# Two cross-attention layers, each followed by a top-two mixture of experts

A Trainium2 kernel in Tile, and a series of changes to it. Each change is traced through the code, then its result is given.

Layer 0 splits its scaled queries and keys into three BF16 parts, spreads the nine part products over 72 contraction rows of `q9` and `k9`, and adds two mask rows and three row-maximum rows. Layer 1 is causal attention in units of four heads, pipelined over k in `attention1`. After each attention, `route` ranks tokens per expert and scatters rows to DRAM by index, and `experts` walks 39 tiles with register-held expert numbers. Generators in `side` are advanced one step per `tick()`, which interleaves preparation, routing and loading with the main loops. PE, Activation, DVE and SP issue in code order under `manual_schedule`, Pool is reordered freely, and tracked tile accesses with slot releases order the engines.

## The inputs

The reference program's inputs, by name, type and shape:

~~~text
x: float32 [8, 256, 128]
ctx_1024: float32 [8, 256, 128]
mask_Bx16xS2_ik1: int32 [8, 16, 256]
L0_xattn_Wq: float32 [128, 128]
L0_xattn_bq: float32 [128]
L0_xattn_Wk: float32 [128, 128]
L0_xattn_bk: float32 [128]
L0_xattn_Wv: float32 [128, 128]
L0_xattn_bv: float32 [128]
L0_ffn_W_router: float32 [128, 8]
L0_ffn_b_router: float32 [8]
L0_ffn_W1: float32 [8, 128, 512]
L0_ffn_b1: float32 [8, 512]
L0_ffn_W2: float32 [8, 512, 128]
L0_ffn_b2: float32 [8, 128]
L1_xattn_w_q: float32 [1024, 128]
L1_xattn_w_k: float32 [1024, 128]
L1_xattn_w_v: float32 [1024, 128]
L1_xattn_w_o: float32 [128, 1024]
L1_ffn_W_gate: float32 [128, 8]
L1_ffn_Wg: float32 [8, 128, 352]
L1_ffn_Wu: float32 [8, 128, 352]
L1_ffn_Wd: float32 [8, 352, 128]
~~~

## The kernel

This version passes the check below.

~~~python
import math
from contextlib import ExitStack
import concourse.bass as bass
import concourse.tile as tile
from concourse import mybir
from concourse.bass import ts
from concourse.masks import make_identity
from concourse._compat import with_exitstack
F32 = mybir.dt.float32
I32 = mybir.dt.int32
BF16 = mybir.dt.bfloat16
AF = mybir.ActivationFunctionType
ALU = mybir.AluOpType
AX = mybir.AxisListType
P = 128
B = 8
S = 256
QT = S // P
D = 128
H = 16
DK0 = 8
DK1 = 64
E = 8
FF0 = 512
FF1 = 352
G = 512
GT = G // P
NG = B * S // G
T = B * S
NT = T // P
NJ = (2 * T + E * (P - 1)) // P
ROW = D + 2
XT = T + P
NX = E * XT + E * P
NEG = -1.0e9
HUGE = 1.0e30
HH = H // 2
NS = QT * HH
LAG = 15
NC = H * DK1 // P
NU = NC // 2
NPART = 3
R_MASK = NPART * NPART * DK0
R_MAX = R_MASK + 2
R_ALL = R_MAX + NPART
VP = 32
EPS = 1e-5
CH0 = [(c * P, P) for c in range(FF0 // P)]
CH1 = [(c, min(P, FF1 - c)) for c in range(0, FF1, P)]
@with_exitstack
def kernel_body(
    ctx: ExitStack,
    tc: tile.TileContext,
    x: bass.AP,
    ctxT: bass.AP,
    hash_k: bass.AP,
    hash_q: bass.AP,
    wq0: bass.AP,
    wk0: bass.AP,
    bq0: bass.AP,
    bk0: bass.AP,
    wv0: bass.AP,
    bv0: bass.AP,
    wr0: bass.AP,
    br0: bass.AP,
    w1: bass.AP,
    b1: bass.AP,
    w2: bass.AP,
    b2: bass.AP,
    wq1: bass.AP,
    wk1: bass.AP,
    wv1: bass.AP,
    wo1: bass.AP,
    wr1: bass.AP,
    wg: bass.AP,
    wu: bass.AP,
    wd: bass.AP,
    out: bass.AP,
):
    nc = tc.nc
    cst = ctx.enter_context(tc.tile_pool(name="cst", bufs=1))
    kv = ctx.enter_context(tc.tile_pool(name="kv", bufs=2))
    wk = ctx.enter_context(tc.tile_pool(name="wk", bufs=2))
    sm = ctx.enter_context(tc.tile_pool(name="sm", bufs=2))
    dp = ctx.enter_context(tc.tile_pool(name="dp", bufs=3, space=bass.MemoryType.DRAM))
    dr = ctx.enter_context(tc.tile_pool(name="dr", bufs=1, space=bass.MemoryType.DRAM))
    ps = ctx.enter_context(tc.tile_pool(name="ps", bufs=2, space=bass.MemoryType.PSUM))
    ET = mybir.EngineType
    ctx.enter_context(tc.manual_schedule(engines={ET.PE, ET.Activation, ET.DVE, ET.SP}))
    def bank(tag, name, dt=F32):
        return ps.tile([P, 512 * 4 // mybir.dt.size(dt)], dt, tag=tag, name=name, bufs=1 if tag in ("pv", "y") else 2)
    writes = {}
    def after(dma, key):
        for w in writes.get(key, ()):
            tc.add_manual_dep(
                dma.ins, w.ins.name,
                mybir.DependencyInfo(mybir.DependencyClass.Sync, mybir.DependencyReason.DATA),
                reason="rows by index",
            )
        return dma
    def free(key, dma):
        tc.declare_no_dep(dma.ins, group=key, reason="disjoint rows")
        tc.add_to_no_dep_group(key, dma.ins)
        writes.setdefault(key, []).append(dma)
    side = []
    def tick():
        for g in list(side):
            if next(g, side) is side:
                side.remove(g)
    def drain():
        while side:
            tick()
    def load(shape, src, name, dt=F32, pool=cst, tag=None, bufs=None, eng=nc.sync):
        t = pool.tile(shape, dt, tag=tag or name, name=name, bufs=bufs)
        eng.dma_start(out=t, in_=src)
        return t
    xb = [cst.tile([P, QT, D], F32, tag=f"x{b}", name=f"x{b}") for b in range(B)]
    xt = [xb[i // QT][:, i % QT, :] for i in range(NT)]
    ct = [cst.tile([P, S], F32, tag=f"c{b}", name=f"c{b}") for b in range(B)]
    def load_x(b):
        nc.sync.dma_start(out=xb[b], in_=x[ts(b, S), :].rearrange("(t p) d -> p t d", p=P))
    def load_c(b):
        nc.sync.dma_start(out=ct[b], in_=ctxT[:, ts(b, S)])
    brow = wk.tile([1, 2, D], F32, tag="xnT4", name="brow", bufs=1)
    with nc.allow_non_contiguous_dma(reason="two rows of biases, once"):
        for i, src in enumerate((bq0, bk0)):
            nc.scalar.dma_start(
                out=brow[:, i, :].rearrange("o (d g j) -> o d g j", d=DK0, g=4),
                in_=src.rearrange("(o j z) g -> o z g j", o=1, z=32)[:, :DK0],
            )
    load_x(0)
    wq0_pad = load([P, 4, P], wq0, "wq0p", pool=wk, tag="g2", bufs=5)
    load_c(0)
    wk0_pad = load([P, 4, P], wk0, "wk0p", pool=wk, tag="g2", bufs=5)
    mask_sb = load([P, S], hash_k.rearrange("b (h s) -> (b h) s", s=S), "mask", dt=I32, pool=wk, tag="ns", bufs=4)
    load_x(1)
    load_c(1)
    wv0_sb = load([P, D], wv0, "wv0")
    bv0_sb = load([P, D], bv0.to_broadcast([P, D]), "bv0")
    load_x(2)
    load_c(2)
    wr0_sb = cst.tile([P, E], F32, tag="wr0", name="wr0")
    br0_sb = cst.tile([P, E], F32, tag="br0", name="br0")
    b2_sb = cst.tile([E, D], F32, tag="b2", name="b2")
    wr1_sb = cst.tile([P, E], F32, tag="wr1", name="wr1")
    w2_sb = cst.tile([P, E, len(CH0), D], F32, tag="w2", name="w2")
    wq1_sb = cst.tile([P, H * DK1], F32, tag="wq1", name="wq1")
    wk1_sb = cst.tile([P, H * DK1], F32, tag="wk1", name="wk1")
    wv1_sb = cst.tile([P, H * DK1], F32, tag="wv1", name="wv1")
    wo1_sb = cst.tile([P, NC, D], F32, tag="wo1", name="wo1")
    wa0 = dr.tile([E, D, FF0 + len(CH0)], F32, tag="wa0", name="wa0")
    wa1 = dr.tile([E, D, 2 * FF1], F32, tag="wa1", name="wa1")
    def put(out, in_):
        return lambda: nc.sync.dma_start(out=out, in_=in_)
    w1s = [put(wa0[e, :, :FF0], w1[e]) for e in range(E)]
    w2s = [put(w2_sb[:, e], w2[e].rearrange("(c p) d -> p c d", p=P)) for e in range(E)]
    w1s += [
        put(t[:, ts(c, 512)], src[:, ts(c, 512)])
        for c in range(2) for t, src in ((wk1_sb, wk1), (wv1_sb, wv1), (wq1_sb, wq1))
    ]
    w1s.append(put(wo1_sb, wo1.rearrange("(c p) d -> p c d", p=P)))
    later = [put(wr0_sb, wr0), put(br0_sb, br0.to_broadcast([P, E])), put(b2_sb, b2), put(wr1_sb, wr1)]
    for b in range(3, B):
        later += [lambda b=b: load_x(b), lambda b=b: load_c(b)] + w1s[:3] + w2s[:1]
        del w1s[:3], w2s[:1]
    later += w2s + w1s
    def load_packed():
        for e in range(E):
            for i, src in enumerate((wg, wu)):
                nc.sync.dma_start(out=wa1[e, :, i * FF1 : (i + 1) * FF1], in_=src[e])
                yield
    def load_later():
        for f in later:
            f()
            yield
            yield
        with nc.allow_non_contiguous_dma(reason="rows of four biases, once"):
            nc.sync.dma_start(out=wa0[:, :, FF0:], in_=b1.rearrange("p (e c) -> e p c", e=E))
        yield
        b2q = cst.tile([E, NPART, D], BF16, tag="b2q", name="b2q")
        b2r = wk.tile([E, D], F32, tag="xT", name="b2r", bufs=3)
        nc.vector.tensor_copy(b2q[:, 0, :], b2_sb)
        nc.vector.tensor_tensor(b2r, b2_sb, b2q[:, 0, :], ALU.subtract)
        nc.vector.tensor_copy(b2q[:, 1, :], b2r)
        nc.vector.tensor_tensor(b2q[:, 2, :], b2r, b2q[:, 1, :], ALU.subtract)
        yield
        for i in range(NPART):
            nc.sync.dma_start(out=b2p[i : i + 1, :], in_=b2q[:, i, :])
        for i in range(2):
            yield
            t = wk.tile([P, E, ROW], I32, tag="rows", name=f"blank{i}")
            nc.gpsimd.memset(t, 0)
            nc.gpsimd.iota(t[:, :, D : D + 1], pattern=[[P, E]], base=2 * T + i * E * P, channel_multiplier=1)
            yield
            yield
            for to in ((xs[0][E * XT :, :], xs[1][E * XT :, :]), (blank,))[i]:
                nc.sync.dma_start(out=to.rearrange("(k p) w -> p k w", p=P), in_=t.bitcast(F32))
    ident = cst.tile([P, P], F32, tag="ident", name="ident")
    make_identity(nc, ident)
    one = cst.tile([1, 1], F32, tag="one", name="one")
    nc.gpsimd.memset(one, 1.0)
    mhalf = cst.tile([P, GT], F32, tag="mhalf", name="mhalf")
    nc.gpsimd.memset(mhalf, -0.5)
    minus1 = cst.tile([P, GT], F32, tag="minus1", name="minus1")
    nc.gpsimd.memset(minus1, -1.0)
    ident_b = cst.tile([P, P], BF16, tag="identb", name="identb")
    nc.vector.tensor_copy(ident_b, ident)
    wq0_sb = cst.tile([P, D], F32, tag="wq0", name="wq0")
    wk0_sb = cst.tile([P, D], F32, tag="wk0", name="wk0")
    b2p = cst.tile([NPART, E * D], BF16, tag="b2p", name="b2p")
    xs = [dr.tile([NX, ROW], F32, tag=f"xs{l}", name=f"xs{l}") for l in range(2)]
    ys = [dr.tile([2 * T + 2 * E * P, D], F32, tag=f"ys{l}", name=f"ys{l}") for l in range(2)]
    blank = dr.tile([E * P, ROW], F32, tag="blank", name="blank")
    q9s, k9s, v0s = [], [], []
    for i in range(3):
        q9s.append(kv.tile([P, H, S], BF16, tag="q9", name=f"q9_{i}", bufs=3))
        k9s.append(kv.tile([P, H, S], BF16, tag="k9", name=f"k9_{i}", bufs=3))
    for i in range(4):
        v0s.append(kv.tile([P, QT, H, VP], F32, tag="v1", name=f"v0_{i}", bufs=4))
    ones = cst.tile([P, P], BF16, tag="ones", name="ones")
    upper = cst.tile([P, P], BF16, tag="upper", name="upper")
    dest = cst.tile([P, NT, 2], I32, tag="dest", name="dest")
    tile_no = cst.tile([P, 1], F32, tag="tno", name="tno")
    full = cst.tile([P, E, NT], F32, tag="full", name="full")
    upto = cst.tile([P, E, E], F32, tag="upto", name="upto")
    tri = cst.tile([P, S], F32, tag="tri", name="tri")
    rev = cst.tile([P, GT, E], F32, tag="rev", name="rev")
    taken = [cst.tile([P, NT + 1, E], F32, tag=f"tk{l}", name=f"tk{l}") for l in range(2)]
    minus = cst.tile([H, S], BF16, tag="minus", name="minus")
    nc.gpsimd.memset(minus, -1.0)
    def for_maxima(i):
        for r in range(R_MAX, R_ALL):
            nc.sync.dma_start(out=k9s[i][r : r + 1, :, :], in_=minus)
    def buffers(i):
        nc.gpsimd.memset(v0s[i], 0.0)
        nc.gpsimd.memset(v0s[i][:, :, :, DK0 : DK0 + 1], 1.0)
    def constants():
        nc.gpsimd.memset(v0s[3], 0.0)
        nc.gpsimd.memset(v0s[3][:, :, :, DK0 : DK0 + 1], 1.0)
        nc.gpsimd.memset(ones, 1.0)
        nc.gpsimd.affine_select(
            out=upper, in_=ones, pattern=[[1, P]], compare_op=ALU.is_gt, fill=0.0,
            base=0, channel_multiplier=-1,
        )
        nc.gpsimd.iota(dest, pattern=[[2 * P, NT], [P, 2]], base=0, channel_multiplier=1)
        nc.gpsimd.iota(tile_no, pattern=[[0, 1]], base=0, channel_multiplier=1, allow_small_or_imprecise_dtypes=True)
        nc.gpsimd.iota(
            full, pattern=[[XT, E], [P, NT]], base=0, channel_multiplier=0, allow_small_or_imprecise_dtypes=True
        )
        yield
        nc.gpsimd.memset(upto, 1.0)
        nc.gpsimd.affine_select(
            out=upto, in_=upto, pattern=[[1, E], [-1, E]], compare_op=ALU.is_ge, fill=0.0,
            base=0, channel_multiplier=0,
        )
        nc.gpsimd.memset(tri, 0.0)
        nc.gpsimd.affine_select(
            out=tri[:, P:], in_=tri[:, P:], pattern=[[-1, P]], compare_op=ALU.is_ge,
            fill=-HUGE, base=0, channel_multiplier=1,
        )
        for e in range(E):
            nc.gpsimd.memset(rev[:, :, e : e + 1], float(E - e))
        for l in range(2):
            nc.gpsimd.tensor_copy(taken[l][:, 0, :], full[:, :, 0])
        yield
    def norm_T(tiles, name, rows=None):
        n = len(tiles)
        mv = sm.tile([P, GT, 2], F32, tag="mv", name=f"mv{name}", bufs=3)
        for i, t in enumerate(tiles):
            st = sm.tile([P, 6], F32, tag="bn", name=f"st{name}_{i}", bufs=3)
            nc.vector.bn_stats(out=st, in_=t)
            nc.vector.bn_aggr(out=mv[:, i, :], in_=st)
            if i == 1 and n > 2:
                yield
        ve = sm.tile([P, GT], F32, tag="ve", name=f"ve{name}", bufs=3)
        nc.vector.tensor_scalar(ve[:, :n], mv[:, :n, 1], EPS, None, ALU.add)
        rs = sm.tile([P, GT], F32, tag="rs", name=f"rs{name}", bufs=3)
        nc.gpsimd.tensor_tensor(rs[:, :n], ve[:, :n], mhalf[:, :n], ALU.pow)
        yield
        yield
        xns = []
        for i, t in enumerate(tiles):
            if rows is None:
                xn = sm.tile([P, D], F32, tag="xn", name=f"xn{name}_{i}", bufs=4)
                to = xn
            else:
                xn = rows[:, i, 0, :D]
                to, t = rows[:, i, :, :D], t.unsqueeze(1).to_broadcast([P, 2, D])
            nc.vector.tensor_scalar(to, t, mv[:, i, 0:1], rs[:, i : i + 1], ALU.subtract, ALU.mult)
            xns.append(xn)
            if i == 1 and n > 2:
                yield
        yield
        pt = bank("pt", f"np{name}")
        for i, xn in enumerate(xns):
            nc.tensor.transpose(pt[:, ts(i, P)], xn, ident)
        xnT = wk.tile([P, n * P], F32, tag=f"xnT{n}", name=f"xnT{name}", bufs=2 if n == QT else 1)
        nc.scalar.copy(xnT, pt[:, : n * P])
        yield
        return xnT
    c0 = [{} for _ in range(B)]
    def prep0(b):
        q9, k9, v = q9s[b % 3], k9s[b % 3], v0s[b % 4]
        xnT = yield from norm_T(xt[b * QT : (b + 1) * QT], f"a{b}")
        pq = bank("pt", f"pq0_{b}")
        nc.tensor.matmul(pq[:, :S], lhsT=wq0_sb, rhs=xnT, start=True, stop=True)
        nc.tensor.matmul(pq[:, S:], lhsT=wk0_sb, rhs=ct[b], start=True, stop=True)
        f = wk.tile([P, 2, S], F32, tag="g2", name=f"qk{b}", bufs=5)
        nc.scalar.activation(f[:, 0, :], pq[:, :S], AF.Identity, bias=bqk[:, 0:1], scale=1.0 / math.sqrt(DK0))
        nc.scalar.activation(f[:, 1, :], pq[:, S:], AF.Identity, bias=bqk[:, 1:2])
        yield
        part = wk.tile([P, NPART, 2, S], BF16, tag="pT", name=f"part{b}")
        rest = wk.tile([P, 2, S], F32, tag="g2", name=f"rest{b}", bufs=5)
        eng = nc.vector if b < 2 else nc.gpsimd
        eng.tensor_copy(part[:, 0], f)
        eng.tensor_tensor(rest, f, part[:, 0], ALU.subtract)
        eng.tensor_copy(part[:, 1], rest)
        eng.tensor_tensor(part[:, 2], rest, part[:, 1], ALU.subtract)
        yield
        pv = bank("pt", f"pvp0_{b}")
        for t in range(QT):
            nc.tensor.matmul(pv[:, ts(t, D)], lhsT=ct[b][:, ts(t, P)], rhs=wv0_sb, start=True, stop=True)
        nc.vector.tensor_tensor(
            v[:, :, :, :DK0],
            pv[:, : QT * D].rearrange("p (t h d) -> p t h d", t=QT, d=DK0),
            bv0_sb.rearrange("p (h d) -> p h d", d=DK0).unsqueeze(1).to_broadcast([P, QT, H, DK0]),
            ALU.add,
        )
        yield
        for _ in range(6 if b >= 2 else 0):
            yield
        for t, k in ((q9, 0), (k9, 2)):
            for i in range(2):
                nc.sync.dma_start(
                    out=t[R_MASK + i : R_MASK + i + 1, :, :], in_=mrow[b * H : (b + 1) * H, k + i, :]
                )
            yield
        rows = dp.tile([2, R_MASK, H, S], BF16, tag="rows", name=f"rows{b}")
        for n, by in ((0, "(i j d) h s -> j (d h) i s"), (1, "(i j d) h s -> i (d h) j s")):
            to = rows[n].rearrange(by, i=NPART, j=NPART)
            eng = nc.scalar if b == 0 and n == 1 else nc.sync
            for i in range(NPART):
                eng.dma_start(out=to[i], in_=part[:, :, n, :])
                if b > 1 and i:
                    yield
        nc.sync.dma_start(out=q9[:R_MASK, :, :], in_=rows[0])
        nc.sync.dma_start(out=k9[:R_MASK, :, :], in_=rows[1])
        yield
    def scores(b, i):
        if i == 0:
            c0[b]["mx"] = sm.tile([P, QT, H], F32, tag="mx", name=f"mx{b}", bufs=3)
        u, qt = divmod(i, QT)
        sc = bank("sc", f"sc{b}_{i}").rearrange("p (h s) -> p h s", s=S)
        for k in range(2):
            h = 2 * u + k
            nc.tensor.matmul(
                sc[:, k, :], lhsT=q9s[b % 3][:R_MAX, h, ts(qt, P)], rhs=k9s[b % 3][:R_MAX, h, :],
                start=True, stop=True,
            )
        nc.vector.tensor_reduce(c0[b]["mx"][:, qt, 2 * u : 2 * u + 2], sc, AX.X, ALU.max)
    def maxima(b, hf):
        mx = c0[b]["mx"][:, :, ts(hf, HH)]
        m3 = sm.tile([P, QT, NPART, HH], BF16, tag="m3", name=f"m3_{b}_{hf}")
        rest = sm.tile([P, QT, HH], F32, tag="mrest", name=f"mrest{b}_{hf}")
        nc.vector.tensor_copy(m3[:, :, 0, :], mx)
        nc.vector.tensor_tensor(rest, mx, m3[:, :, 0, :], ALU.subtract)
        nc.vector.tensor_copy(m3[:, :, 1, :], rest)
        nc.vector.tensor_tensor(m3[:, :, 2, :], rest, m3[:, :, 1, :], ALU.subtract)
        yield
        pm = bank("pt", f"pm{b}_{hf}", BF16)
        for qt in range(QT):
            nc.tensor.transpose(
                pm[: NPART * HH, ts(qt, P)], m3[:, qt].rearrange("p r h -> p (r h)"), ident_b
            )
        mT = sm.tile([NPART * HH, S], BF16, tag="mT", name=f"mT{b}_{hf}")
        nc.scalar.copy(mT, pm[: NPART * HH, :S])
        yield
        for r in range(NPART):
            nc.sync.dma_start(
                out=q9s[b % 3][R_MAX + r : R_MAX + r + 1, ts(hf, HH), :], in_=mT[ts(r, HH), :]
            )
        yield
    def probs(b, h):
        st = bank("st", f"st{b}_{h}")
        for t in range(QT):
            nc.tensor.matmul(
                st[:, ts(t, S)], lhsT=k9s[b % 3][:R_ALL, h, ts(t, P)], rhs=q9s[b % 3][:R_ALL, h, :],
                start=True, stop=True,
            )
        if h % 4 == 0:
            c0[b][h // 4] = wk.tile([P, 4, QT, S], F32, tag="pr", name=f"pT0_{b}_{h}", bufs=3)
        pT = c0[b][h // 4][:, h % 4]
        nc.scalar.activation(pT.rearrange("p t s -> p (t s)"), st, AF.Exp)
    def values0(b, g):
        if g % 2 == 0:
            c0[b]["o"] = bank(("pv", "y")[g // 2], f"o0_{b}_{g}").rearrange("p (g s) -> p g s", s=S)
        for t in range(QT):
            for j in range(4):
                h = 4 * g + j
                nc.tensor.matmul(
                    c0[b]["o"][32 * j : 32 * j + VP, g % 2, :], lhsT=v0s[b % 4][:, t, h, :],
                    rhs=c0[b][g][:, j, t, :], start=(t == 0), stop=(t == QT - 1),
                )
    def finish0(b, hf):
        o = c0[b]["o"].rearrange("p g s -> p (g s)")
        oT = wk.tile([P, 2, S], F32, tag="g2", name=f"oT0_{b}_{hf}", bufs=5)
        nc.scalar.copy(oT.rearrange("p g s -> p (g s)"), o)
        yield
        pt = bank("pt", f"po0_{b}_{hf}")
        for t in range(QT):
            for i in range(2):
                nc.tensor.transpose(pt[:, ts(2 * t + i, P)], oT[:, i, ts(t, P)], ident)
        o = pt.rearrange("p (a z) -> p a z", z=VP)
        rd = sm.tile([P, H], F32, tag="rd", name=f"rd{b}_{hf}")
        nc.vector.reciprocal(rd, o[:, :, DK0])
        on = sm.tile([P, H, DK0], F32, tag="on", name=f"on{b}_{hf}")
        nc.vector.tensor_tensor(on, o[:, :, :DK0], rd.unsqueeze(2).to_broadcast([P, H, DK0]), ALU.mult)
        yield
        w = HH * DK0
        xi = xb[b][:, :, ts(hf, w)]
        nc.vector.tensor_tensor(xi, xi, on.rearrange("p (t h) d -> p t (h d)", t=QT), ALU.add)
    def route(l, t0, GT, eng=nc.vector):
        name = f"{l}_{t0}"
        wr, br = ((wr0_sb, br0_sb), (wr1_sb, None))[l]
        tiles = slice(t0, t0 + GT)
        rows = wk.tile([P, G // P, 2, ROW], F32, tag="rows", name=f"rows{name}")[:, :GT]
        nc.gpsimd.tensor_copy(rows[:, :, :, D].bitcast(I32), dest[:, tiles, :])
        xnT = yield from norm_T(xt[tiles], f"r{name}", rows)
        pl = bank("pt", f"pl{name}")
        for i in range(GT):
            nc.tensor.matmul(pl[:, ts(i, E)], lhsT=xnT[:, ts(i, P)], rhs=wr, start=True, stop=True)
        def s8(tag):
            return sm.tile([P, GT, E], F32, tag=tag + str(GT), name=f"{tag}{name}", bufs=1)
        def s1(tag):
            return sm.tile([P, GT], F32, tag=tag + str(GT), name=f"{tag}{name}", bufs=1)
        def over(t):
            return t.unsqueeze(2).to_broadcast([P, GT, E])
        lg = s8("lg")
        logits = pl[:, : GT * E].rearrange("p (t e) -> p t e", e=E)
        if br is None:
            nc.vector.tensor_copy(lg, logits)
        else:
            nc.vector.tensor_tensor(lg, logits, br.unsqueeze(1).to_broadcast([P, GT, E]), ALU.add)
        oh = sm.tile([P, 2, GT, E], F32, tag=f"oh{GT}", name=f"oh{name}", bufs=1)
        def first_max(src, k):
            m, cand, c = s1(f"m{k}"), s8(f"ca{k}"), s1(f"c{k}")
            nc.vector.tensor_reduce(m, src, AX.X, ALU.max)
            nc.vector.tensor_tensor(cand, src, over(m), ALU.is_equal)
            nc.vector.tensor_tensor(cand, cand, rev[:, :GT], ALU.mult)
            nc.vector.tensor_reduce(c, cand, AX.X, ALU.max)
            nc.vector.tensor_tensor(oh[:, k], rev[:, :GT], over(c), ALU.is_equal)
            return m
        m1 = first_max(lg, 0)
        yield
        rest = s8("rest")
        nc.vector.scalar_tensor_tensor(rest, oh[:, 0], -HUGE, lg, ALU.mult, ALU.add)
        m2 = first_max(rest, 1)
        both = sm.tile([P, GT, E], BF16, tag=f"both{GT}", name=f"both{name}")
        eng.tensor_tensor(both, oh[:, 0], oh[:, 1], ALU.add)
        d, ex = s1("d"), s1("ex")
        eng.tensor_tensor(d, m2, m1, ALU.subtract)
        nc.scalar.activation(ex, d, AF.Exp)
        yield
        pr = bank("pt", f"pr{name}")[:, : 2 * GT * E].rearrange("p (a t e) -> p a t e", a=2, e=E)
        for a, m in enumerate((upper, ones)):
            nc.tensor.matmul(
                pr[:, a].rearrange("p t e -> p (t e)"), lhsT=m, rhs=both.rearrange("p t e -> p (t e)"),
                start=True, stop=True,
            )
        if eng is nc.gpsimd:
            seen = sm.tile([P, 2, GT, E], F32, tag=f"seen{GT}", name=f"seen{name}", bufs=1)
            nc.scalar.copy(seen, pr)
            pr = seen
        for i in range(GT):
            k = t0 + i
            eng.tensor_tensor(taken[l][:, k + 1, :], taken[l][:, k, :], pr[:, 1, i, :], ALU.add)
        rank = s8("rank")
        eng.tensor_tensor(rank, pr[:, 0], taken[l][:, tiles, :], ALU.add)
        slot = sm.tile([P, 2, GT, E], F32, tag=f"slot{GT}", name=f"slot{name}", bufs=1)
        eng.tensor_tensor(slot, oh, rank.unsqueeze(1).to_broadcast([P, 2, GT, E]), ALU.mult)
        at = sm.tile([P, 2, GT], F32, tag=f"at{GT}", name=f"at{name}", bufs=1)
        if eng is nc.vector:
            eng.tensor_reduce(at, slot, AX.X, ALU.add)
        else:
            for n in (4, 2, 1):
                to = at.unsqueeze(3) if n == 1 else slot[:, :, :, :n]
                eng.tensor_tensor(to, slot[:, :, :, :n], slot[:, :, :, n : 2 * n], ALU.add)
        ati = sm.tile([P, 2, GT], I32, tag=f"ati{GT}", name=f"ati{name}", bufs=2)
        eng.tensor_copy(ati, at)
        eng.tensor_scalar(d, ex, 1.0, None, ALU.add)
        if eng is nc.vector:
            eng.reciprocal(rows[:, :, 0, D + 1], d)
        else:
            eng.tensor_tensor(rows[:, :, 0, D + 1], d, minus1[:, :GT], ALU.pow)
        eng.tensor_tensor(rows[:, :, 1, D + 1], ex, rows[:, :, 0, D + 1], ALU.mult)
        for i in range(GT):
            for k in range(2):
                to = bass.IndirectOffsetOnAxis(ap=ati[:, k, i : i + 1], axis=0)
                free(
                    f"xs{l}",
                    nc.gpsimd.indirect_dma_start(
                        out=xs[l][:, :], out_offset=to, in_=rows[:, i, k, :], in_offset=None
                    ),
                )
    def table(l):
        n = taken[l][:, NT, :]
        last = sm.tile([P, E], I32, tag="last", name=f"last{l}")
        nc.vector.tensor_copy(last, n)
        has = sm.tile([P, E, NT], F32, tag="has", name=f"has{l}", bufs=1)
        nc.vector.tensor_tensor(has, n.unsqueeze(2).to_broadcast([P, E, NT]), full, ALU.is_gt)
        nt = sm.tile([P, E], F32, tag="nt", name=f"nt{l}")
        nc.vector.tensor_reduce(nt, has, AX.X, ALU.add)
        cum = sm.tile([P, E, E], F32, tag="cum", name=f"cum{l}", bufs=1)
        nc.vector.tensor_tensor(cum, nt.unsqueeze(1).to_broadcast([P, E, E]), upto, ALU.mult)
        end = sm.tile([P, E], F32, tag="end", name=f"end{l}")
        nc.vector.tensor_reduce(end, cum, AX.X, ALU.add)
        past = sm.tile([P, 2, E], F32, tag="past", name=f"past{l}")
        nc.vector.tensor_scalar(past[:, 0, :], end, tile_no, None, ALU.is_le)
        nc.vector.tensor_tensor(past[:, 1, :], past[:, 0, :], nt, ALU.mult)
        ek = sm.tile([P, 2], F32, tag="ek", name=f"ek{l}")
        nc.vector.tensor_reduce(ek, past, AX.X, ALU.add)
        k = sm.tile([P, 2], F32, tag="k", name=f"k{l}")
        nc.vector.tensor_scalar(k[:, 0:1], ek[:, 1:2], tile_no, -float(P), ALU.subtract, ALU.mult)
        tab = sm.tile([P, 2], I32, tag="tab", name=f"tab{l}")
        nc.vector.scalar_tensor_tensor(tab[:, 1:2], ek[:, 0:1], float(XT), k[:, 0:1], ALU.mult, ALU.add)
        nc.vector.tensor_scalar(tab[:, 0:1], ek[:, 0:1], float(E - 1), None, ALU.min)
        for i in range(E):
            eng = (nc.sync, nc.scalar)[i % 2]
            row = eng.value_load(last[0:1, i : i + 1], min_val=0, max_val=NX - P)
            free(f"xs{l}", eng.dma_start(out=xs[l][bass.ds(row, P), :], in_=blank[ts(i, P), :]))
        return tab
    def experts(l, tab):
        ch = (CH0, CH1)[l]
        w2nd = second[l].rearrange("p e c d -> p (e c d)")
        regs, tiles = {}, {}
        def look_up(j):
            def get(i, eng, hi):
                return nc.values_load(
                    tab[j : j + 1, i : i + 1], engines=(eng,), min_val=0, max_val=hi,
                    skip_runtime_bounds_check_because="table() keeps it in range for any counts",
                )
            e, row, pe = get(0, ET.SP, E - 1), get(1, ET.SP, NX - P), get(0, ET.PE, E - 1)
            regs[j] = (e, row, pe)
        def fetch(j):
            e, row, _ = regs[j]
            xj = wk.tile([P, ROW], F32, tag="xj", name=f"xj{l}_{j}", bufs=10)
            after(nc.sync.dma_start(out=xj, in_=xs[l][bass.ds(row, P), :]), f"xs{l}")
            src = (wa0, wa1)[l]
            if j % 2 == 0:
                tiles["w"] = wk.tile([P, 2, 2 * FF1], F32, tag="pr", name=f"wj{l}_{j}", bufs=3)
            wj = tiles["w"][:, j % 2, : src.shape[2]]
            nc.sync.dma_start(out=wj, in_=src[bass.ds(e, 1), :, :].rearrange("o p w -> p (o w)"))
            tiles[j] = {"x": xj, "w": wj}
        def flip(j):
            pt = bank("pt", f"px{l}_{j}")[:, :P]
            nc.tensor.transpose(pt, tiles[j]["x"][:, :D], ident)
            xT = wk.tile([P, P], F32, tag="xT", name=f"xT{l}_{j}", bufs=3)
            (nc.vector.tensor_copy if l == 0 else nc.scalar.copy)(xT, pt)
            tiles[j]["xT"] = xT
        def hidden(j):
            xT, wj = tiles[j]["xT"], tiles[j]["w"]
            if l == 0:
                hs, phs = [], []
                for z in range(2):
                    hs.append(wk.tile([P, 2, P], F32, tag="g2", name=f"h{l}_{j}_{z}", bufs=5))
                    phs.append(bank(("sc", "st")[z], f"ph{l}_{j}_{z}"))
                    for i in range(2):
                        o = (2 * z + i) * P
                        nc.tensor.matmul(phs[z][:, ts(i, P)], lhsT=wj[:, o : o + P], rhs=xT, start=True, stop=True)
                for i in range(2):
                    bias = [wj[:, FF0 + c : FF0 + c + 1] for c in (i, 2 + i)]
                    nc.scalar.activation(hs[0][:, i, :], phs[0][:, ts(i, P)], AF.Relu, bias=bias[0])
                    nc.vector.tensor_scalar(hs[1][:, i, :], phs[1][:, ts(i, P)], bias[1], 0.0, ALU.add, ALU.max)
                tiles[j]["h"] = [hs[c // 2][:, c % 2, :] for c in range(len(ch))]
                return
            h = wk.tile([P, len(ch), P], F32, tag="g2", name=f"h{l}_{j}", bufs=5)
            ph = bank("sc", f"ph{l}_{j}")
            for c, (o, n) in enumerate(ch):
                nc.tensor.matmul(ph[:n, ts(c, P)], lhsT=wj[:, o : o + n], rhs=xT, start=True, stop=True)
            pu = bank("st", f"pu{l}_{j}")
            for c, (o, n) in enumerate(ch):
                nc.tensor.matmul(pu[:n, ts(c, P)], lhsT=wj[:, FF1 + o : FF1 + o + n], rhs=xT, start=True, stop=True)
            k, n = len(ch) - 1, ch[-1][1]
            s = wk.tile([P, len(ch), P], F32, tag="ns", name=f"s{l}_{j}", bufs=4)
            for part, cols in ((slice(0, P), slice(0, k)), (slice(0, n), slice(k, k + 1))):
                a = slice(cols.start * P, cols.stop * P)
                nc.scalar.activation(s[part, cols, :].rearrange("p c s -> p (c s)"), ph[part, a], AF.Silu)
                nc.vector.tensor_tensor(
                    h[part, cols, :].rearrange("p c s -> p (c s)"),
                    s[part, cols, :].rearrange("p c s -> p (c s)"), pu[part, a], ALU.mult,
                )
            tiles[j]["h"] = [h[:, c, :] for c in range(len(ch))]
        def result(j):
            t = tiles.pop(j)
            e = regs.pop(j)[2]
            y = bank(("y", "pv")[j % 2], f"y{l}_{j}")[:, :D]
            if l == 0:
                nc.tensor.matmul(y, lhsT=ones[:NPART, :], rhs=b2p[:, bass.ds(e * D, D)], start=True, stop=False)
            for c, (o, n) in enumerate(ch):
                nc.tensor.matmul(
                    y, lhsT=t["h"][c][:n, :], rhs=w2nd[:n, bass.ds(e * (len(ch) * D) + c * D, D)],
                    start=(l == 1 and c == 0), stop=(c == len(ch) - 1),
                )
            yj = wk.tile([P, D], F32, tag="yj", name=f"yj{l}_{j}", bufs=3)
            nc.vector.tensor_scalar(yj, y, t["x"][:, D + 1 : D + 2], None, ALU.mult)
            to = bass.IndirectOffsetOnAxis(ap=t["x"][:, D : D + 1].bitcast(I32), axis=0)
            free(f"ys{l}", nc.gpsimd.indirect_dma_start(out=ys[l][:, :], out_offset=to, in_=yj, in_offset=None))
        ahead = 4
        for j in range(ahead):
            look_up(j)
        for j in range(ahead):
            fetch(j)
        flip(0)
        for j in range(NJ + 1):
            if j + ahead < NJ:
                look_up(j + ahead)
            if j < NJ:
                hidden(j)
            if j + 1 < NJ:
                flip(j + 1)
            if j >= 1:
                result(j - 1)
            if j + ahead < NJ:
                fetch(j + ahead)
            tick()
    def combine(l, b):
        tag, bufs = ("pr", 3) if l == 1 or b < 2 else ("xnT4", 1)
        y = wk.tile([P, QT, 2, D], F32, tag=tag, name=f"yy{l}_{b}", bufs=bufs)
        src = ys[l][ts(b, 2 * S), :].rearrange("(a p) d -> p a d", p=P)
        after(nc.sync.dma_start(out=y.rearrange("p t k d -> p (t k) d"), in_=src), f"ys{l}")
        yield
        eng = nc.gpsimd if l == 1 and b % 3 == 2 else nc.vector
        eng.tensor_tensor(y[:, :, 0, :], y[:, :, 0, :], y[:, :, 1, :], ALU.add)
        eng.tensor_tensor(xb[b], xb[b], y[:, :, 0, :], ALU.add)
        if l == 1:
            nc.sync.dma_start(out=out[ts(b, S), :].rearrange("(t p) d -> p t d", p=P), in_=xb[b])
    c1 = [{} for _ in range(B)]
    def project(b, w, which):
        c = c1[b]
        pb = bank("pt", f"p{which}1_{b}_{w}")
        if which == "v":
            hf, t = divmod(w, 2)
            if t == 0:
                c["v", hf] = kv.tile([P, QT, 512], F32, tag="v1", name=f"v1_{b}_{hf}", bufs=4)
            nc.tensor.matmul(pb, lhsT=ct[b][:, ts(t, P)], rhs=wv1_sb[:, ts(hf, 512)], start=True, stop=True)
            nc.vector.tensor_copy(c["v", hf][:, t, :], pb)
            return
        if w == 0:
            c[which] = kv.tile([P, NC, S], F32, tag=which + "9", name=f"{which}1_{b}", bufs=3)
        for i in range(2):
            wt, src = (wk1_sb, ct[b]) if which == "k" else (wq1_sb, c["xnT"])
            nc.tensor.matmul(pb[:, ts(i, S)], lhsT=wt[:, ts(2 * w + i, P)], rhs=src, start=True, stop=True)
        to = c[which][:, 2 * w : 2 * w + 2, :].rearrange("p c s -> p (c s)")
        if which == "k":
            nc.vector.tensor_copy(to, pb)
        else:
            nc.scalar.activation(to, pb, AF.Copy, scale=1.0 / math.sqrt(DK1))
    def enter1(b):
        yield from combine(0, b)
        c1[b]["xnT"] = yield from norm_T(xt[b * QT : (b + 1) * QT], f"b{b}")
    def keys_values(b):
        for w in range(NU):
            project(b, w, "k")
            yield
            project(b, w, "v")
            yield
    units = [{} for _ in range(B * NU)]
    def scores1(k):
        b, w = divmod(k, NU)
        u = units[k]
        u["s"] = {}
        for a in range(2):
            c = 2 * w + a
            for r in range(2):
                u["s"][a, r] = bank(("sc", "st")[a], f"s1_{k}_{a}_{r}")
            for qt, n in ((1, S), (0, P)):
                for r in range(2):
                    rows = slice(DK1 * r, DK1 * (r + 1))
                    nc.tensor.matmul(
                        u["s"][a, r][:, (1 - qt) * S : (1 - qt) * S + n],
                        lhsT=c1[b]["q"][rows, c, ts(qt, P)], rhs=c1[b]["k"][rows, c, :n],
                        start=True, stop=True,
                    )
        u["sum"] = sm.tile([P, 8], F32, tag="sum", name=f"sum{k}", bufs=4)
        u["p"] = wk.tile([P, 4, S + P], F32, tag="pr", name=f"p1_{k}", bufs=3)
    def least(k, i):
        u = units[k]
        s = u["s"][divmod(i, 2)]
        ns = wk.tile([P, S + P], F32, tag="ns", name=f"ns{k}_{i}", bufs=4)
        nm = sm.tile([P, 2], F32, tag="nm", name=f"nm{k}_{i}", bufs=4)
        for a, (o, n) in enumerate(((0, S), (S, P))):
            nc.vector.tensor_tensor_reduce(
                out=ns[:, o : o + n], in0=s[:, o : o + n], in1=tri[:, S - n :], scale=-1.0, scalar=3.0e38,
                op0=ALU.add, op1=ALU.min, accum_out=nm[:, a : a + 1],
            )
        u["n", i] = (ns, nm)
    def exps(k, i):
        u = units[k]
        ns, nm = u.pop(("n", i))
        p = u["p"][:, i, :]
        for a, (o, n) in enumerate(((0, S), (S, P))):
            nc.scalar.activation(
                p[:, o : o + n], ns[:, o : o + n], AF.Exp, bias=nm[:, a : a + 1], scale=-1.0,
                accum_out=u["sum"][:, 2 * i + a : 2 * i + a + 1],
            )
    def normalise(k):
        u = units[k]
        rd = sm.tile([P, 8], F32, tag="rd1", name=f"rd1_{k}", bufs=2)
        nc.vector.reciprocal(rd, u["sum"])
        rd = rd.rearrange("p (i a) -> p i a", a=2)
        for a, (o, n) in enumerate(((0, S), (S, P))):
            p = u["p"][:, :, o : o + n]
            nc.gpsimd.tensor_tensor(p, p, rd[:, :, a : a + 1].to_broadcast([P, 4, n]), ALU.mult)
    def flip1(k, z):
        u = units[k]
        if z == 0:
            u["pT"] = wk.tile([P, 12, P], F32, tag="pT", name=f"pT1_{k}", bufs=2)
        pt = bank("pt", f"pt1_{k}_{z}")
        for n in range(4):
            i, m = divmod(4 * z + n, 3)
            nc.tensor.transpose(pt[:, ts(n, P)], u["p"][:, i, (S, 0, P)[m] :][:, :P], ident)
        to = u["pT"][:, 4 * z : 4 * z + 4, :].rearrange("p a q -> p (a q)")
        (nc.vector.tensor_copy if z == 1 else nc.scalar.copy)(to, pt)
    def values1(k):
        b, w = divmod(k, NU)
        u = units[k]
        o = bank("pv", f"o1_{k}").rearrange("p (a s) -> p a s", s=S)
        v = c1[b]["v", w // 2]
        for a in range(2):
            for t in range(QT):
                for r in range(2):
                    i = 2 * a + r
                    cols = ts(4 * (w % 2) + i, DK1)
                    pT = u["pT"][:, 3 * i + 2 * t : 3 * i + 2 + t, :].rearrange("p a q -> p (a q)")
                    nc.tensor.matmul(
                        o[DK1 * r : DK1 * (r + 1), a, t * P :], lhsT=v[:, t, cols], rhs=pT,
                        start=(t == 0), stop=True, skip_group_check=True,
                    )
        oT = wk.tile([P, 2, S], F32, tag="g2", name=f"oT1_{k}", bufs=5)
        nc.vector.tensor_copy(oT.rearrange("p a s -> p (a s)"), o.rearrange("p a s -> p (a s)"))
        c1[b].setdefault("oT", []).append(oT)
    def output(b, qt):
        y = bank("y", f"y1_{b}_{qt}")[:, :D]
        for c in range(NC):
            nc.tensor.matmul(
                y, lhsT=c1[b]["oT"][c // 2][:, c % 2, ts(qt, P)], rhs=wo1_sb[:, c, :],
                start=(c == 0), stop=(c == NC - 1),
            )
        xi = xt[b * QT + qt]
        nc.vector.tensor_tensor(xi, y, xi, ALU.add)
    def attention1():
        n = B * NU
        for k in range(n + 4):
            b, w = divmod(k, NU)
            here, flips = k < n, 0 <= k - 2 < n
            if here:
                scores1(k)
                if w == NU - 2 and b + 3 < B:
                    side.append(enter1(b + 3))
            if 0 <= k - 1 < n:
                normalise(k - 1)
            nxt = b + 1 < B and here
            for z in range(3):
                if flips:
                    flip1(k - 2, z)
                if here:
                    least(k, z)
                if nxt:
                    project(b + 1, w, "kvq"[z])
                if here:
                    exps(k, z)
            bo, wo = divmod(k - 6, NU)
            tick()
            if here:
                least(k, 3)
            if 0 <= bo < B and wo in (0, 1):
                output(bo, wo)
                if wo == 1 and (bo % 2 == 1 or bo == B - 2) and bo + 1 < B:
                    m = QT if bo == B - 2 else GT
                    side.append(route(1, QT * (bo + 1) - m, m))
            if flips:
                values1(k - 2)
            if here:
                exps(k, 3)
    for t, pad in ((wq0_sb, wq0_pad), (wk0_sb, wk0_pad)):
        nc.gpsimd.tensor_copy(
            t.rearrange("p (d h) -> p h d", h=H),
            pad.rearrange("p g (j z) -> p (g j) z", z=32)[:, :, :DK0],
        )
    bqk = cst.tile([P, 2], F32, tag="bqk", name="bqk")
    pb = bank("pt", "pb")
    for i in range(2):
        nc.tensor.matmul(pb[:, i : i + 1], lhsT=brow[:, i, :], rhs=one, start=True, stop=True)
    nc.vector.tensor_scalar(bqk[:, 0:1], pb[:, 0:1], 1.0 / math.sqrt(DK0), None, ALU.mult)
    nc.vector.tensor_copy(bqk[:, 1:2], pb[:, 1:2])
    mrow = wk.tile([P, 4, S], BF16, tag="ns", name="mrow", bufs=4)
    first = prep0(0)
    next(first)
    next(first)
    next(first)
    nc.vector.tensor_scalar(mrow[:, 0, :], mask_sb, NEG, None, ALU.mult)
    nc.vector.tensor_scalar(mrow[:, 1, :], mask_sb, -NEG, NEG, ALU.mult, ALU.add)
    nc.vector.tensor_scalar(mrow[:, 2, :], mask_sb, -1.0, 1.0, ALU.mult, ALU.add)
    nc.vector.tensor_copy(mrow[:, 3, :], mask_sb)
    side.append(first)
    tick()
    tick()
    for i in range(3):
        buffers(i)
    tick()
    side.append(prep0(1))
    drain()
    for i in range(3):
        for_maxima(i)
    side += [constants(), load_later()]
    for n in range(NS * B + LAG + 24):
        b, i = divmod(n, NS)
        if n < NS * B:
            scores(b, i)
        if 0 <= n - LAG < H * B:
            probs(*divmod(n - LAG, H))
        g, r = divmod(n - LAG - 5, 4)
        if r == 0 and 0 <= g < 4 * B:
            values0(*divmod(g, 4))
            if g % 2:
                side.append(finish0(g // 4, g % 4 // 2))
        if i in (HH, 0) and HH <= n <= NS * B:
            side.append(maxima((n - 1) // NS, 1 if i == 0 else 0))
        if i == 2 and b + 2 < B:
            side.append(prep0(b + 2))
        if i == 6 and b in (3, 5, 7):
            side.append(route(0, 2 * (b - 3), GT, nc.gpsimd))
        if n == NS * B + 6:
            side.append(route(0, NT - 2 * QT, QT))
        if n == NS * B + 8:
            side.append(keys_values(0))
        tick()
    second = {0: w2_sb}
    side.append(route(0, NT - QT, QT))
    drain()
    experts(0, table(0))
    second[1] = cst.tile([P, E, len(CH1), D], F32, tag="w2", name="wd")
    side += [enter1(0), enter1(1)]
    drain()
    for w in range(NU):
        project(0, w, "q")
    side.append(enter1(2))
    tick()
    tick()
    side.append(load_packed())
    for c, (o, m) in enumerate(CH1):
        nc.sync.dma_start(out=second[1][:m, :, c, :], in_=wd[:, o : o + m, :].rearrange("e p d -> p e d"))
    attention1()
    side.append(route(1, NT - QT, QT))
    drain()
    experts(1, table(1))
    for b in range(B):
        side.append(combine(1, b))
    drain()
def _layout(inputs):
    import numpy as np
    a = {k: np.asarray(v) for k, v in inputs.items()}
    def heads0(w):
        t = np.zeros((D, 4, 4, 32), w.dtype)
        t[..., :DK0] = w.T.reshape(D, 4, 4, DK0)
        return t.reshape(D, 4, P)
    def bias0(v):
        t = np.zeros((4, 32, 4), v.dtype)
        t[:, :DK0, :] = v.reshape(4, 4, DK0).transpose(1, 2, 0)
        return t.reshape(P, 4)
    mask = a["mask_Bx16xS2_ik1"]
    laid = {
        "x": a["x"].reshape(B * S, D),
        "ctxT": a["ctx_1024"].reshape(B * S, D).T,
        "hash_k": mask.reshape(B, H * S),
        "hash_q": mask.reshape(B, H, QT, P).transpose(3, 0, 2, 1).reshape(P, B * QT * H),
        "wq0": heads0(a["L0_xattn_Wq"]),
        "wk0": heads0(a["L0_xattn_Wk"]),
        "bq0": bias0(a["L0_xattn_bq"]),
        "bk0": bias0(a["L0_xattn_bk"]),
        "wv0": a["L0_xattn_Wv"].T,
        "bv0": a["L0_xattn_bv"].reshape(1, D),
        "wr0": a["L0_ffn_W_router"],
        "br0": a["L0_ffn_b_router"].reshape(1, E),
        "w1": a["L0_ffn_W1"],
        "b1": a["L0_ffn_b1"].reshape(E, FF0 // P, P).transpose(2, 0, 1).reshape(P, -1),
        "w2": a["L0_ffn_W2"],
        "b2": a["L0_ffn_b2"],
        "wq1": a["L1_xattn_w_q"].T,
        "wk1": a["L1_xattn_w_k"].T,
        "wv1": a["L1_xattn_w_v"].T,
        "wo1": a["L1_xattn_w_o"].T,
        "wr1": a["L1_ffn_W_gate"],
        "wg": a["L1_ffn_Wg"],
        "wu": a["L1_ffn_Wu"],
        "wd": a["L1_ffn_Wd"],
    }
    return {k: np.ascontiguousarray(v) for k, v in laid.items()}
def kernel(**inputs):
    import concourse.bacc as _bacc
    from concourse.bass_utils import run_bass_kernel_spmd as _run
    nc = _bacc.Bacc("TRN2", target_bir_lowering=False, num_devices=1)
    arrays, args = {}, []
    for name, v in _layout(inputs).items():
        arrays[f"in_{name}"] = v
        args.append(nc.dram_tensor(f"in_{name}", v.shape, mybir.dt.from_np(v.dtype), kind="ExternalInput").ap())
    args.append(nc.dram_tensor("out_0", (B * S, D), F32, kind="ExternalOutput").ap())
    with tile.TileContext(nc) as tc:
        kernel_body(tc, *args)
    r = _run(nc, [arrays], core_ids=[0])
    return r.results[0]["out_0"].reshape(B, S, D)
~~~

## The check

Each version is built for the chip and then run in the instruction-level simulator with its race detector on. The run must end, and the outputs must be finite and agree with the reference within bounds. A version can fail by a data race (a PSUM bank conflict among them), a semaphore race, a deadlock, NaN or inf, wrong values, a read of memory that it has not written, or a refusal by the build. The simulator fills memory that was never written with NaN and refuses most reads of bytes that still belong to an earlier tile. Tile gives a tile its slot at its first write; tiles of one tag take their slots in the order in which the code first writes them, while other ready work may be reordered; a deadlock over slots is found when the kernel is built.

## Change 1, to the kernel above

~~~diff
--- before.py
+++ after.py
@@ -335,12 +335,21 @@
                     out=t[R_MASK + i : R_MASK + i + 1, :, :], in_=mrow[b * H : (b + 1) * H, k + i, :]
                 )
             yield
+        if b == 0:
+            queues = [nc.sync, nc.scalar, nc.sync, nc.scalar, nc.gpsimd]
+            for i in range(NPART):
+                for j in range(NPART):
+                    r = (i * NPART + j) * DK0
+                    for n, t in ((0, q9), (1, k9)):
+                        queues.append(queues.pop(0))
+                        queues[-1].dma_start(out=t[r : r + DK0, :, :], in_=part[:, (i, j)[n], n, :])
+            yield
+            return
         rows = dp.tile([2, R_MASK, H, S], BF16, tag="rows", name=f"rows{b}")
         for n, by in ((0, "(i j d) h s -> j (d h) i s"), (1, "(i j d) h s -> i (d h) j s")):
             to = rows[n].rearrange(by, i=NPART, j=NPART)
-            eng = nc.scalar if b == 0 and n == 1 else nc.sync
             for i in range(NPART):
-                eng.dma_start(out=to[i], in_=part[:, :, n, :])
+                nc.sync.dma_start(out=to[i], in_=part[:, :, n, :])
                 if b > 1 and i:
                     yield
         nc.sync.dma_start(out=q9[:R_MASK, :, :], in_=rows[0])
@@ -456,9 +465,9 @@
         nc.vector.scalar_tensor_tensor(rest, oh[:, 0], -HUGE, lg, ALU.mult, ALU.add)
         m2 = first_max(rest, 1)
         both = sm.tile([P, GT, E], BF16, tag=f"both{GT}", name=f"both{name}")
-        eng.tensor_tensor(both, oh[:, 0], oh[:, 1], ALU.add)
+        nc.vector.tensor_tensor(both, oh[:, 0], oh[:, 1], ALU.add)
         d, ex = s1("d"), s1("ex")
-        eng.tensor_tensor(d, m2, m1, ALU.subtract)
+        nc.vector.tensor_tensor(d, m2, m1, ALU.subtract)
         nc.scalar.activation(ex, d, AF.Exp)
         yield
         pr = bank("pt", f"pr{name}")[:, : 2 * GT * E].rearrange("p (a t e) -> p a t e", a=2, e=E)
~~~

For the first batch, the change copies `part` straight into `q9` and `k9` by DMAs on three queues instead of through DRAM `rows`, and computes `both` and `d` in `route` on `nc.vector`. Two things are to be checked: whether each eight-row block receives the `part` piece and element order that the `rows` route gave, and whether `scores` reads `q9s[0]` and `k9s[0]` only after all those DMAs land.

The columns of `wq0_sb` and `wk0_sb` run as d*16+h, so partition d*16+h of `part` holds head h, dimension d. The pattern `"(i j d) h s -> j (d h) i s"` put q piece i into row (3i+j)*8+d, and the k pattern put piece j there. The new loop uses `r = (i * NPART + j) * DK0` and `part[:, (i, j)[n], n, :]`, which is piece i for `q9` and piece j for `k9`. The source walks 128 partitions and the target 8 rows of 16 heads, both in the order d, h, s. Nine blocks fill rows 0 to 71.

`drain()` exhausts `first` before the loop calls `scores`, whose matmuls read rows `:R_MAX` of both tiles, 74 rows: nine block DMAs and two `mrow` DMAs per tile. The three queues give no order among them, but each is a recorded write, so the matmul waits for the full completion count of all eleven of each tile.

In `route`, `oh`, `m1` and `m2` are DVE results too, the 0/1 sums are exact in BF16, and the later write of `d` reads `ex`, which `Exp` makes from `d`.

Verdict: it passes the check.

Result: the version passed the check.

## Change 2, on top of change 1

~~~diff
--- before.py
+++ after.py
@@ -87,7 +87,11 @@
     ps = ctx.enter_context(tc.tile_pool(name="ps", bufs=2, space=bass.MemoryType.PSUM))
     ET = mybir.EngineType
     ctx.enter_context(tc.manual_schedule(engines={ET.PE, ET.Activation, ET.DVE, ET.SP}))
+    third = ["pt", "pt", "y"]
     def bank(tag, name, dt=F32):
+        if tag == "any":
+            third.append(third.pop(0))
+            tag = third[-1]
         return ps.tile([P, 512 * 4 // mybir.dt.size(dt)], dt, tag=tag, name=name, bufs=1 if tag in ("pv", "y") else 2)
     writes = {}
     def after(dma, key):
@@ -107,6 +111,15 @@
         for g in list(side):
             if next(g, side) is side:
                 side.remove(g)
+    turn = []
+    def one_by_one(g):
+        def run():
+            while turn:
+                yield from turn[0]
+                turn.pop(0)
+        turn.append(g)
+        if len(turn) == 1:
+            side.append(run())
     def drain():
         while side:
             tick()
@@ -207,7 +220,8 @@
     nc.vector.tensor_copy(ident_b, ident)
     wq0_sb = cst.tile([P, D], F32, tag="wq0", name="wq0")
     wk0_sb = cst.tile([P, D], F32, tag="wk0", name="wk0")
-    b2p = cst.tile([NPART, E * D], BF16, tag="b2p", name="b2p")
+    b2p = cst.tile([P, E * D], BF16, tag="b2p", name="b2p")
+    nc.gpsimd.memset(b2p, 0.0)
     xs = [dr.tile([NX, ROW], F32, tag=f"xs{l}", name=f"xs{l}") for l in range(2)]
     ys = [dr.tile([2 * T + 2 * E * P, D], F32, tag=f"ys{l}", name=f"ys{l}") for l in range(2)]
     blank = dr.tile([E * P, ROW], F32, tag="blank", name="blank")
@@ -232,8 +246,10 @@
         for r in range(R_MAX, R_ALL):
             nc.sync.dma_start(out=k9s[i][r : r + 1, :, :], in_=minus)
     def buffers(i):
-        nc.gpsimd.memset(v0s[i], 0.0)
-        nc.gpsimd.memset(v0s[i][:, :, :, DK0 : DK0 + 1], 1.0)
+        nc.vector.memset(v0s[i], 0.0)
+        nc.vector.memset(v0s[i][:, :, :, DK0 : DK0 + 1], 1.0)
+    for i in range(3):
+        buffers(i)
     def constants():
         nc.gpsimd.memset(v0s[3], 0.0)
         nc.gpsimd.memset(v0s[3][:, :, :, DK0 : DK0 + 1], 1.0)
@@ -504,6 +520,8 @@
         eng.tensor_tensor(rows[:, :, 1, D + 1], ex, rows[:, :, 0, D + 1], ALU.mult)
         for i in range(GT):
             for k in range(2):
+                if eng is nc.gpsimd:
+                    yield
                 to = bass.IndirectOffsetOnAxis(ap=ati[:, k, i : i + 1], axis=0)
                 free(
                     f"xs{l}",
@@ -604,7 +622,7 @@
             e = regs.pop(j)[2]
             y = bank(("y", "pv")[j % 2], f"y{l}_{j}")[:, :D]
             if l == 0:
-                nc.tensor.matmul(y, lhsT=ones[:NPART, :], rhs=b2p[:, bass.ds(e * D, D)], start=True, stop=False)
+                nc.tensor.matmul(y, lhsT=ones, rhs=b2p[:, bass.ds(e * D, D)], start=True, stop=False)
             for c, (o, n) in enumerate(ch):
                 nc.tensor.matmul(
                     y, lhsT=t["h"][c][:n, :], rhs=w2nd[:n, bass.ds(e * (len(ch) * D) + c * D, D)],
@@ -646,7 +664,7 @@
     c1 = [{} for _ in range(B)]
     def project(b, w, which):
         c = c1[b]
-        pb = bank("pt", f"p{which}1_{b}_{w}")
+        pb = bank("any", f"p{which}1_{b}_{w}")
         if which == "v":
             hf, t = divmod(w, 2)
             if t == 0:
@@ -719,12 +737,13 @@
         rd = rd.rearrange("p (i a) -> p i a", a=2)
         for a, (o, n) in enumerate(((0, S), (S, P))):
             p = u["p"][:, :, o : o + n]
-            nc.gpsimd.tensor_tensor(p, p, rd[:, :, a : a + 1].to_broadcast([P, 4, n]), ALU.mult)
+            eng = nc.vector if k == B * NU - 1 and a == 1 else nc.gpsimd
+            eng.tensor_tensor(p, p, rd[:, :, a : a + 1].to_broadcast([P, 4, n]), ALU.mult)
     def flip1(k, z):
         u = units[k]
         if z == 0:
             u["pT"] = wk.tile([P, 12, P], F32, tag="pT", name=f"pT1_{k}", bufs=2)
-        pt = bank("pt", f"pt1_{k}_{z}")
+        pt = bank("any", f"pt1_{k}_{z}")
         for n in range(4):
             i, m = divmod(4 * z + n, 3)
             nc.tensor.transpose(pt[:, ts(n, P)], u["p"][:, i, (S, 0, P)[m] :][:, :P], ident)
@@ -749,7 +768,7 @@
         nc.vector.tensor_copy(oT.rearrange("p a s -> p (a s)"), o.rearrange("p a s -> p (a s)"))
         c1[b].setdefault("oT", []).append(oT)
     def output(b, qt):
-        y = bank("y", f"y1_{b}_{qt}")[:, :D]
+        y = bank("pv", f"y1_{b}_{qt}")[:, :D]
         for c in range(NC):
             nc.tensor.matmul(
                 y, lhsT=c1[b]["oT"][c // 2][:, c % 2, ts(qt, P)], rhs=wo1_sb[:, c, :],
@@ -768,6 +787,11 @@
                     side.append(enter1(b + 3))
             if 0 <= k - 1 < n:
                 normalise(k - 1)
+            bo, wo = divmod(k - 6, NU)
+            if 0 <= bo < B and wo in (0, 1):
+                output(bo, wo)
+                if wo == 1 and bo + 1 < B:
+                    one_by_one(route(1, QT * bo, QT))
             nxt = b + 1 < B and here
             for z in range(3):
                 if flips:
@@ -778,19 +802,14 @@
                     project(b + 1, w, "kvq"[z])
                 if here:
                     exps(k, z)
-            bo, wo = divmod(k - 6, NU)
             tick()
             if here:
                 least(k, 3)
-            if 0 <= bo < B and wo in (0, 1):
-                output(bo, wo)
-                if wo == 1 and (bo % 2 == 1 or bo == B - 2) and bo + 1 < B:
-                    m = QT if bo == B - 2 else GT
-                    side.append(route(1, QT * (bo + 1) - m, m))
             if flips:
                 values1(k - 2)
             if here:
                 exps(k, 3)
+            tick()
     for t, pad in ((wq0_sb, wq0_pad), (wk0_sb, wk0_pad)):
         nc.gpsimd.tensor_copy(
             t.rearrange("p (d h) -> p h d", h=H),
@@ -814,8 +833,6 @@
     side.append(first)
     tick()
     tick()
-    for i in range(3):
-        buffers(i)
     tick()
     side.append(prep0(1))
     drain()
@@ -838,14 +855,14 @@
         if i == 2 and b + 2 < B:
             side.append(prep0(b + 2))
         if i == 6 and b in (3, 5, 7):
-            side.append(route(0, 2 * (b - 3), GT, nc.gpsimd))
+            one_by_one(route(0, 2 * (b - 3), GT, nc.gpsimd))
         if n == NS * B + 6:
-            side.append(route(0, NT - 2 * QT, QT))
+            one_by_one(route(0, NT - 2 * QT, QT))
         if n == NS * B + 8:
             side.append(keys_values(0))
         tick()
     second = {0: w2_sb}
-    side.append(route(0, NT - QT, QT))
+    one_by_one(route(0, NT - QT, QT))
     drain()
     experts(0, table(0))
     second[1] = cst.tile([P, E, len(CH1), D], F32, tag="w2", name="wd")
@@ -860,7 +877,7 @@
     for c, (o, m) in enumerate(CH1):
         nc.sync.dma_start(out=second[1][:m, :, c, :], in_=wd[:, o : o + m, :].rearrange("e p d -> p e d"))
     attention1()
-    side.append(route(1, NT - QT, QT))
+    one_by_one(route(1, NT - QT, QT))
     drain()
     experts(1, table(1))
     for b in range(B):
~~~

The change rotates `project` and `flip1` over the `pt` and `y` banks, queues two-tile routes through `one_by_one`, and moves `output`, the `v0s` memsets and the bias matmul's extent. Two things are to be checked: whether `keys_values(0)` takes `y` only while no `o0` accumulation holds it, and whether the two `xnT2` slots suffice for `enter1` and `route` in code order.

`keys_values(0)` enters `side` at n = 136 and makes one `project` call per tick. These are the first draws from `third`, which deals pt, pt, y, so the third call (n = 138) and the sixth (n = 141, "v" with w = 2) get `y`, a tag with one slot. `values0(7, 2)` runs at n = 20 + 4*30 = 140 and opens its `o0` tile in `y`. `values0(7, 3)` completes that tile at n = 144, and `finish0(7, 1)` copies it in that tick.

PE issues in code order. Its matmul of n = 141 waits for the `y` slot; the slot waits for `nc.scalar.copy` in `finish0`; the copy waits for the PE matmuls of n = 144; those stand behind n = 141. One slot, one holder: the circle is closed.

`xnT2` is a second fault. At k = 8 batches 3 and 4 hold both slots, so ACT's copy in `route(1, 0, QT)` waits for `project(3, 3, "q")` at k = 11, while PE's `values1(7)` at k = 9 needs a later ACT copy. `attention1` follows the layer-0 loop, so `y` is met first.

Verdict: it deadlocks.

Result: the version deadlocked.

~~~text
DeadlockException: Deadlock detected!
Tile pv1_0_2_2824 (needed by I-2826, InstMatmult from kernel.py::672) is waiting for a slot of tag 'y' of pool 'ps' (bufs=1); all of that tag's slots are held by o0_7_2_2779.
Tile rows1_2_5795 (needed by I-5796, InstTensorCopy from kernel.py::452) is waiting for a slot of tag 'rows' of pool 'wk' (bufs=2); all of that tag's slots are held by rows0_14_2859, rows1_0_5336.
If the tiles on a line above must be live at the same time, raise bufs= for their tag or give some of them another tag.
  line 934, in kernel: with tile.TileContext(nc) as tc:
~~~

## Change 3, on top of change 1

~~~diff
--- before.py
+++ after.py
@@ -86,8 +86,12 @@
     dr = ctx.enter_context(tc.tile_pool(name="dr", bufs=1, space=bass.MemoryType.DRAM))
     ps = ctx.enter_context(tc.tile_pool(name="ps", bufs=2, space=bass.MemoryType.PSUM))
     ET = mybir.EngineType
-    ctx.enter_context(tc.manual_schedule(engines={ET.PE, ET.Activation, ET.DVE, ET.SP}))
+    ctx.enter_context(tc.manual_schedule(engines={ET.PE, ET.Activation, ET.DVE, ET.SP, ET.Pool}))
+    third = ["pt", "pt", "y"]
     def bank(tag, name, dt=F32):
+        if tag == "any":
+            third.append(third.pop(0))
+            tag = third[-1]
         return ps.tile([P, 512 * 4 // mybir.dt.size(dt)], dt, tag=tag, name=name, bufs=1 if tag in ("pv", "y") else 2)
     writes = {}
     def after(dma, key):
@@ -207,7 +211,8 @@
     nc.vector.tensor_copy(ident_b, ident)
     wq0_sb = cst.tile([P, D], F32, tag="wq0", name="wq0")
     wk0_sb = cst.tile([P, D], F32, tag="wk0", name="wk0")
-    b2p = cst.tile([NPART, E * D], BF16, tag="b2p", name="b2p")
+    b2p = cst.tile([P, E * D], BF16, tag="b2p", name="b2p")
+    nc.gpsimd.memset(b2p, 0.0)
     xs = [dr.tile([NX, ROW], F32, tag=f"xs{l}", name=f"xs{l}") for l in range(2)]
     ys = [dr.tile([2 * T + 2 * E * P, D], F32, tag=f"ys{l}", name=f"ys{l}") for l in range(2)]
     blank = dr.tile([E * P, ROW], F32, tag="blank", name="blank")
@@ -504,6 +509,8 @@
         eng.tensor_tensor(rows[:, :, 1, D + 1], ex, rows[:, :, 0, D + 1], ALU.mult)
         for i in range(GT):
             for k in range(2):
+                if eng is nc.gpsimd:
+                    yield
                 to = bass.IndirectOffsetOnAxis(ap=ati[:, k, i : i + 1], axis=0)
                 free(
                     f"xs{l}",
@@ -604,7 +611,7 @@
             e = regs.pop(j)[2]
             y = bank(("y", "pv")[j % 2], f"y{l}_{j}")[:, :D]
             if l == 0:
-                nc.tensor.matmul(y, lhsT=ones[:NPART, :], rhs=b2p[:, bass.ds(e * D, D)], start=True, stop=False)
+                nc.tensor.matmul(y, lhsT=ones, rhs=b2p[:, bass.ds(e * D, D)], start=True, stop=False)
             for c, (o, n) in enumerate(ch):
                 nc.tensor.matmul(
                     y, lhsT=t["h"][c][:n, :], rhs=w2nd[:n, bass.ds(e * (len(ch) * D) + c * D, D)],
@@ -646,7 +653,7 @@
     c1 = [{} for _ in range(B)]
     def project(b, w, which):
         c = c1[b]
-        pb = bank("pt", f"p{which}1_{b}_{w}")
+        pb = bank("any" if b else "pt", f"p{which}1_{b}_{w}")
         if which == "v":
             hf, t = divmod(w, 2)
             if t == 0:
@@ -719,12 +726,13 @@
         rd = rd.rearrange("p (i a) -> p i a", a=2)
         for a, (o, n) in enumerate(((0, S), (S, P))):
             p = u["p"][:, :, o : o + n]
-            nc.gpsimd.tensor_tensor(p, p, rd[:, :, a : a + 1].to_broadcast([P, 4, n]), ALU.mult)
+            eng = nc.vector if k == B * NU - 1 and a == 1 else nc.gpsimd
+            eng.tensor_tensor(p, p, rd[:, :, a : a + 1].to_broadcast([P, 4, n]), ALU.mult)
     def flip1(k, z):
         u = units[k]
         if z == 0:
             u["pT"] = wk.tile([P, 12, P], F32, tag="pT", name=f"pT1_{k}", bufs=2)
-        pt = bank("pt", f"pt1_{k}_{z}")
+        pt = bank("any", f"pt1_{k}_{z}")
         for n in range(4):
             i, m = divmod(4 * z + n, 3)
             nc.tensor.transpose(pt[:, ts(n, P)], u["p"][:, i, (S, 0, P)[m] :][:, :P], ident)
@@ -749,7 +757,7 @@
         nc.vector.tensor_copy(oT.rearrange("p a s -> p (a s)"), o.rearrange("p a s -> p (a s)"))
         c1[b].setdefault("oT", []).append(oT)
     def output(b, qt):
-        y = bank("y", f"y1_{b}_{qt}")[:, :D]
+        y = bank("pv", f"y1_{b}_{qt}")[:, :D]
         for c in range(NC):
             nc.tensor.matmul(
                 y, lhsT=c1[b]["oT"][c // 2][:, c % 2, ts(qt, P)], rhs=wo1_sb[:, c, :],
@@ -764,10 +772,15 @@
             here, flips = k < n, 0 <= k - 2 < n
             if here:
                 scores1(k)
-                if w == NU - 2 and b + 3 < B:
-                    side.append(enter1(b + 3))
+                if w == 0 and 1 <= b and b + 2 < B:
+                    side.append(enter1(b + 2))
             if 0 <= k - 1 < n:
                 normalise(k - 1)
+            bo, wo = divmod(k - 6, NU)
+            if 0 <= bo < B and wo in (0, 1):
+                output(bo, wo)
+                if wo == 1 and bo + 1 < B:
+                    side.append(route(1, QT * bo, QT))
             nxt = b + 1 < B and here
             for z in range(3):
                 if flips:
@@ -778,19 +791,14 @@
                     project(b + 1, w, "kvq"[z])
                 if here:
                     exps(k, z)
-            bo, wo = divmod(k - 6, NU)
             tick()
             if here:
                 least(k, 3)
-            if 0 <= bo < B and wo in (0, 1):
-                output(bo, wo)
-                if wo == 1 and (bo % 2 == 1 or bo == B - 2) and bo + 1 < B:
-                    m = QT if bo == B - 2 else GT
-                    side.append(route(1, QT * (bo + 1) - m, m))
             if flips:
                 values1(k - 2)
             if here:
                 exps(k, 3)
+            tick()
     for t, pad in ((wq0_sb, wq0_pad), (wk0_sb, wk0_pad)):
         nc.gpsimd.tensor_copy(
             t.rearrange("p (d h) -> p h d", h=H),
~~~

The change puts Pool under the manual schedule, rotates banks for `flip1` and later `project` calls, starts `enter1(b + 2)` at the start of batches 1 to 5, and routes layer 1 two tiles at a time. Two things are to be checked: whether every slot awaited by a Pool instruction is released by work earlier in code order, and whether `xnT2` always has a free slot when `route` or `enter1` writes it.

All five engines now issue in code order, so the build can deadlock over slots only if some first write comes when every slot of its tag holds a tile accessed later in the code. Pool first writes `rows`, two slots: the gpsimd routes span n = 54–70, 86–102 and 118–134, the blanks 77–79 and 80–82, `route(0, NT - 2 * QT, QT)` 134–140. A layer-1 route takes seven steps, k = 4bo+7 to 4bo+10; the next begins at 4bo+11. Pool's `part` lives 14 of the 16 ticks between `prep0` starts, with two `pT` slots. `rs` has three slots and at most two live tiles. The `rest` of `prep0` is one of at most three live `g2` tiles in five slots, and the four-tile routes do not overlap, so their single-slot tags serve one route at a time.

`enter1(b + 2)`, appended at k = 4b, writes `xnT2` in its fifth step, at 4b+2, and `project(b + 2, 3, "q")` reads it last at 4b+7. Batch 2's tile, written at k = 1, joins only batch 1's. A route writes `xnT2` at 4bo+8 and reads it last at 4bo+9. Batch bo+2's tile ended at 4bo+7 and batch bo+4's starts at 4bo+10, so only batch bo+3's stands beside it. Two slots are enough. `keys_values(0)` keeps to `pt`, and in `attention1` each `y` or `pv` tile is read for the last time in the call that fills it.

Verdict: it passes the check.

Result: the version passed the check.
